# A change to a kernel

A Trainium2 kernel in Tile for eight cores. Each change is traced through the code before it is run; then its result is given, and at the end why.

## The inputs

From the reference program:

~~~python
kernel_name = 'mk_adaln_d1_jaxref_r8_efa4a6'
~~~

The reference program's inputs, by name, type and shape, before any split over the cores:

~~~text
L0_attn_x: bfloat16 [2, 1024, 256]
L0_attn_g_norm: bfloat16 [256]
L0_attn_Wq: bfloat16 [256, 2048]
L0_attn_Wkv: bfloat16 [256, 256]
L0_attn_Wout: bfloat16 [2048, 256]
L0_attn_g_out: bfloat16 [256]
L0_ffn_router_w: bfloat16 [8, 256]
L0_ffn_w1: bfloat16 [8, 352, 256]
L0_ffn_w2: bfloat16 [8, 256, 176]
L0_c: bfloat16 [2, 256]
L0_wmod: bfloat16 [256, 1536]
~~~

## The kernel

This version passes the check below.

~~~python
import concourse.tile as tile
import concourse.bass as bass
from concourse import mybir
from concourse.masks import make_identity
BF = mybir.dt.bfloat16
F16 = mybir.dt.float16
F32 = mybir.dt.float32
U32 = mybir.dt.uint32
AF = mybir.ActivationFunctionType
OP = mybir.AluOpType
AX = mybir.AxisListType
ET = mybir.EngineType
_ALL = ("core_a", "core_b", "hbm")
GROUPS = [list(range(8))]
def input_shard_spec():
    return {
        "L0_attn_x": (None, _ALL, None),
        "L0_ffn_w1": (_ALL, None, None),
        "L0_ffn_w2": (_ALL, None, None),
    }
def kernel(tc, ins, outs):
    nc = tc.nc
    from contextlib import ExitStack
    with ExitStack() as ctx:
        sb = ctx.enter_context(tc.sbuf_pool(name="sb", bufs=1))
        wk = ctx.enter_context(tc.sbuf_pool(name="wk", bufs=2))
        dram = ctx.enter_context(tc.tile_pool(name="dram", bufs=1, space=bass.MemoryType.DRAM))
        psS = ctx.enter_context(tc.psum_pool(name="psS", bufs=3))
        psO = ctx.enter_context(tc.psum_pool(name="psO", bufs=3))
        psM = ctx.enter_context(tc.psum_pool(name="psM", bufs=2))
        every = [sb.tile([128, 8, 258], F16, name=f"every{b}") for b in range(2)]
        W1 = sb.tile([128, 4, 1408], BF, name="W1")
        W2d = dram.tile([8, 2, 88, 256], BF, name="W2d")
        fall = [sb.tile([128, 8, 256], BF, name=f"fall{b}") for b in range(2)]
        ctx.enter_context(tc.manual_schedule(engines={ET.PE, ET.Activation, ET.DVE, ET.Pool, ET.SP}))
        cc = ctx.enter_context(tc.collective(
            replica_groups=GROUPS, sems=6,
            shared_outs=[every[0][:], every[1][:], W1[:], W2d[:], fall[0][:], fall[1][:]]))
        _body(tc, nc, ins, outs[0], sb, wk, psS, psO, psM, every, W1, W2d, fall, cc)
def _body(tc, nc, ins, out, sb, wk, psS, psO, psM, every, W1, W2d, fall, cc):
    x_d, wmod_d, c_d = ins["L0_attn_x"], ins["L0_wmod"], ins["L0_c"]
    V, S, G, PE = nc.vector, nc.scalar, nc.gpsimd, nc.tensor
    def pm(shape, dt=F32, name="pm"):
        return psM.tile(shape, dt, tag="pm", name=name)
    def pS(shape, dt=F32, name="s"):
        return psS.tile(shape, dt, tag="s", name=name)
    def pO(shape, dt=F32, name="o"):
        return psO.tile(shape, dt, tag="o", name=name)
    cT = sb.tile([128, 2, 2], BF, name="cT")
    for b in range(2):
        nc.sync.dma_start(out=cT[:, b, :], in_=c_d[b].rearrange("(k p) -> p k", p=128))
    x = sb.tile([128, 2, 256], BF, name="x")
    nc.scalar.dma_start(out=x[:], in_=x_d.rearrange("b p c -> p b c"))
    wm0 = sb.tile([128, 2, 512], BF, name="wm0")
    wmr = wmod_d.rearrange("(k p) n -> p k n", p=128)
    nc.sync.dma_start(out=wm0[:], in_=wmr[:, :, 0:512])
    gn = sb.tile([128, 2], BF, name="gn")
    nc.sync.dma_start(out=gn[:], in_=ins["L0_attn_g_norm"].rearrange("(k p) -> p k", p=128))
    wkv = sb.tile([128, 2, 256], BF, name="wkv")
    nc.sync.dma_start(out=wkv[:], in_=ins["L0_attn_Wkv"].rearrange("(k p) n -> p k n", p=128))
    wq = sb.tile([128, 2, 2048], BF, name="wq")
    wqr = ins["L0_attn_Wq"].rearrange("(k p) n -> p k n", p=128)
    for i in range(2):
        nc.sync.dma_start(out=wq[:, :, 1024 * i:1024 * i + 1024], in_=wqr[:, :, 1024 * i:1024 * i + 1024])
    w1o = sb.tile([88, 4, 256], BF, name="w1o")
    nc.sync.dma_start(out=w1o[:], in_=ins["L0_ffn_w1"][0].rearrange("(t p) c -> p t c", p=88))
    w2o = sb.tile([128, 2, 176], BF, name="w2o")
    nc.sync.dma_start(out=w2o[:], in_=ins["L0_ffn_w2"][0].rearrange("(t p) c -> p t c", p=128))
    rw8 = sb.tile([8, 256], BF, name="rw8")
    nc.sync.dma_start(out=rw8[:], in_=ins["L0_ffn_router_w"][:, :])
    gob = sb.tile([128, 256], BF, name="gob")
    nc.sync.dma_start(out=gob[:], in_=ins["L0_attn_g_out"][:].partition_broadcast(128))
    mhalf = sb.tile([128, 4], F32, name="mhalf")
    V.memset(mhalf[:], -0.5)
    dz = sb.tile([128, 512], BF, name="dz")
    V.memset(dz[:], 0.0)
    send = [sb.tile([128, 258], F16, name=f"send{b}") for b in range(2)]
    for b in range(2):
        V.memset(send[b][:, 256:258], 1.0)
    warm = sb.tile([128, 1], F32, name="warm")
    S.activation(out=warm[:], in_=dz[:, 0:1], func=AF.Tanh)
    idb = sb.tile([128, 128], BF, name="idb")
    make_identity(nc, idb[:])
    idh = sb.tile([128, 128], F16, name="idh")
    V.tensor_copy(idh[:], idb[:])
    iota8 = sb.tile([128, 8], F32, name="iota8")
    G.iota(iota8[:], [[1, 8]], base=0, channel_multiplier=0, allow_small_or_imprecise_dtypes=True)
    dps = pS([128, 512], name="dummy")
    def dummies(n, w=512):
        for _ in range(n):
            PE.matmul(dps[:, 0:w], dz[:, 0:128], dz[:, 0:w], start=True, stop=True)
    dummies(8)
    th = sb.tile([128, 2, 2], F32, name="th")
    S.activation(out=th[:], in_=cT[:], func=AF.Tanh, scale=0.5)
    chc = sb.tile([128, 2, 2], F32, name="chc")
    V.tensor_scalar(chc[:], cT[:], 0.5, None, OP.mult)
    sc = sb.tile([128, 2, 2], F16, name="sc")
    V.scalar_tensor_tensor(sc[:], th[:], 1.0, chc[:], OP.add, OP.mult)
    def stats(src, name):
        st = sb.tile([128, 6], F32, name="st_" + name)
        V.bn_stats(st[:], src)
        mv = sb.tile([128, 2], F32, name="mv_" + name)
        V.bn_aggr(mv[:], st[:])
        return mv
    def rsq(out_ap, src, eps, eng=V):
        n = src.shape[-1]
        e = wk.tile([128, n], F32, name="rsq_e", bufs=6)
        eng.tensor_scalar(e[:], src, eps, None, OP.add)
        G.tensor_tensor(out_ap, e[:], mhalf[:, 0:n], OP.pow)
    r1 = [sb.tile([128, 1], F32, name=f"r1_{b}") for b in range(2)]
    xc = [sb.tile([128, 256], F32, name=f"xc{b}") for b in range(2)]
    for b in range(2):
        mv = stats(x[:, b, :], f"h1_{b}")
        rsq(r1[b][:], mv[:, 1:2], 1e-5)
        V.tensor_scalar(xc[b][:], x[:, b, :], mv[:, 0:1], None, OP.subtract)
    gnf = sb.tile([128, 2], F32, name="gnf")
    V.tensor_copy(gnf[:], gn[:])
    def mod_mm(dst, b, w, col):
        for k in range(2):
            PE.matmul(dst, sc[:, b, k:k + 1].to_broadcast([128, 128]), w[:, k, col:col + dst.shape[-1]],
                      start=(k == 0), stop=(k == 1))
    CA = [None, None]
    SA = [None, None]
    for b in range(2):
        CA[b] = pO([128, 256], name=f"ca{b}")
        mod_mm(CA[b][:], b, wm0, 256)
        SA[b] = pO([128, 256], name=f"sa{b}") if b == 0 else pS([128, 256], name="sa1")
        mod_mm(SA[b][:], b, wm0, 0)
    dummies(5, 256)
    xnT = [sb.tile([128, 2, 128], F16, name=f"xnT{b}") for b in range(2)]
    epsk = [sb.tile([128, 1], F32, name=f"epsk{b}") for b in range(2)]
    epsq = [sb.tile([128, 1], F32, name=f"epsq{b}") for b in range(2)]
    r2 = [sb.tile([128, 1], F32, name=f"r2_{b}") for b in range(2)]
    def head_xn(b):
        z = sb.tile([128, 256], F32, name=f"z{b}")
        V.scalar_tensor_tensor(z[:], CA[b][:], 1.0, xc[b][:], OP.add, OP.mult)
        h = sb.tile([128, 256], F32, name=f"h{b}")
        hs = sb.tile([128, 1], F32, name=f"hs{b}")
        V.scalar_tensor_tensor(h[:], z[:], r1[b][:], SA[b][:], OP.mult, OP.add, accum_out=hs[:])
        V.tensor_scalar(hs[:], hs[:], 1.0 / 256, None, OP.mult)
        xn = sb.tile([128, 256], F16, name=f"xn{b}")
        V.tensor_scalar(xn[:], h[:], hs[:], None, OP.subtract)
        tp = pm([128, 2, 128], F16, name="xnT_ps")
        for k in range(2):
            PE.transpose(tp[:, k, :], xn[:, k * 128:(k + 1) * 128], idh[:])
        V.tensor_scalar(xnT[b][:, 0, :], tp[:, 0, :], gnf[:, 0:1], None, OP.mult)
        S.activation(out=xnT[b][:, 1, :], in_=tp[:, 1, :], func=AF.Copy, scale=gnf[:, 1:2])
        mv = stats(h[:], f"h2_{b}")
        rsq(r2[b][:], mv[:, 1:2], 1e-5)
        V.tensor_scalar(epsk[b][:], mv[:, 1:2], 1e-5, 6.25e-14, OP.add, OP.mult)
        V.tensor_scalar(epsq[b][:], mv[:, 1:2], 1e-5, 2.0 ** -12 * 1e-12, OP.add, OP.mult)
    def head_kv1(b):
        kv = pm([128, 256], name="kv_ps")
        for k in range(2):
            PE.matmul(kv[:], xnT[b][:, k, :], wkv[:, k, :], start=(k == 0), stop=(k == 1))
        sqk = sb.tile([128, 128], F32, name=f"sqk{b}")
        ssk = sb.tile([128, 1], F32, name=f"ssk{b}")
        S.activation(out=sqk[:], in_=kv[:, 0:128], func=AF.Square, scale=0.25, accum_out=ssk[:])
        rk = sb.tile([128, 1], F32, name=f"rk{b}")
        rsq(rk[:], ssk[:], epsk[b][:], G)
        V.tensor_scalar(send[b][:, 128:256], kv[:, 128:256], r2[b][:], None, OP.mult)
        return kv, rk
    def head_kv2(b, kv, rk):
        kn = sb.tile([128, 128], F16, name=f"kn{b}")
        V.tensor_scalar(kn[:], kv[:, 0:128], rk[:], None, OP.mult)
        kt = pm([128, 128], F16, name="kT_ps")
        PE.transpose(kt[:], kn[:], idh[:])
        V.tensor_copy(send[b][:, 0:128], kt[:])
    def head_send(b):
        cc.remote_dma_broadcast_einops(every[b][:], send[b][:], remote_sem=cc.sems[b], repeat="R p f -> S p R f")
        cc.wait_inc(cc.sems[b], 16, acquire=[every[b][:]])
    qT = [sb.tile([128, 16, 128], F16, name=f"qT{b}") for b in range(2)]
    def q_chunk(b, j, alloc):
        qp = alloc([128, 4, 128], name="q_ps")
        for k in range(2):
            PE.matmul(qp[:], xnT[b][:, k, :], wq[:, k, j * 512:(j + 1) * 512], start=(k == 0), stop=(k == 1))
        yield
        ss = wk.tile([128, 4], F32, name="ss", bufs=4)
        sq = wk.tile([128, 4, 128], F32, name="sq")
        for h in range(4):
            S.activation(out=sq[:, h, :], in_=qp[:, h, :], func=AF.Square, scale=0.25, accum_out=ss[:, h:h + 1])
            if h % 2 == 1:
                yield
        r = wk.tile([128, 4], F32, name="rq", bufs=4)
        rsq(r[:], ss[:], epsq[b][:], G)
        yield
        yield
        qn = wk.tile([128, 4, 128], F16, name="qn", bufs=3)
        V.tensor_tensor(qn[:], qp[:], r[:].unsqueeze(2).to_broadcast([128, 4, 128]), OP.mult)
        yield
        yield
        tp = pm([128, 4, 128], F16, name="qT_ps")
        for h in range(4):
            PE.transpose(tp[:, h, :], qn[:, h, :], idh[:])
        yield
        V.tensor_copy(qT[b][:, 4 * j:4 * j + 4, :], tp[:])
        yield
    def run(g, n=99):
        for _ in range(n):
            if next(g, 0) == 0:
                return
    head_xn(0)
    kvA = head_kv1(0)
    q0 = q_chunk(0, 0, pO)
    run(q0, 4)
    q1 = q_chunk(0, 1, pO)
    run(q1, 1)
    head_kv2(0, *kvA)
    head_send(0)
    run(q0)
    run(q1)
    head_xn(1)
    q2 = q_chunk(0, 2, pO)
    run(q2, 4)
    kvB = head_kv1(1)
    q3 = q_chunk(0, 3, pO)
    run(q3, 4)
    head_kv2(1, *kvB)
    head_send(1)
    run(q2)
    run(q3)
    wm1 = sb.tile([128, 2, 1024], BF, name="wm1")
    nc.sync.dma_start(out=wm1[:], in_=wmr[:, :, 512:1536])
    wo = sb.tile([128, 16, 256], BF, name="wo")
    nc.sync.dma_start(out=wo[:], in_=ins["L0_attn_Wout"].rearrange("(k p) n -> p k n", p=128))
    w1t = sb.tile([128, 2, 352], BF, name="w1t")
    w2t = sb.tile([88, 2, 256], BF, name="w2t")
    W2 = sb.tile([128, 11, 256], BF, name="W2")
    esel = sb.tile([128, 1408], F16, name="esel")
    wpad = [sb.tile([128, 128], F16, name=f"wpad{b}") for b in range(2)]
    rwT = sb.tile([128, 2, 8], BF, name="rwT")
    def expert_prep():
        p1 = pm([128, 2, 352], BF, name="w1_ps")
        for k in range(2):
            for t in range(4):
                PE.transpose(p1[:, k, t * 88:(t + 1) * 88], w1o[:, t, k * 128:(k + 1) * 128], idb[0:88, 0:88])
        yield
        V.tensor_copy(w1t[:], p1[:])
        p2 = pm([88, 2, 256], BF, name="w2_ps")
        for t in range(2):
            for hh in range(2):
                PE.transpose(p2[:, t, hh * 128:(hh + 1) * 128], w2o[:, hh, t * 88:(t + 1) * 88], idb[:])
        yield
        V.tensor_copy(w2t[:], p2[:])
        rt = pm([128, 2, 8], BF, name="rw_ps")
        for k in range(2):
            PE.transpose(rt[:, k, :], rw8[:, k * 128:(k + 1) * 128], idb[0:8, 0:8])
        yield
        V.tensor_copy(rwT[:], rt[:])
        cc.remote_dma_broadcast_einops(
            W1[:].rearrange("p a (r i) -> p a r i", r=8), w1t[:].rearrange("p k (a i) -> p (k a) i", a=2),
            remote_sem=cc.sems[2], repeat="R p a i -> S p a R i")
        cc.remote_dma_broadcast_einops(
            W2d[:], w2t[:], remote_sem=cc.sems[3], repeat="R p t h -> S R t p h")
        cc.wait_inc(cc.sems[2], 16, acquire=[W1[:]])
        cc.wait_inc(cc.sems[3], 16, acquire=[W2d[:]])
        nc.sync.dma_start(out=W2[:], in_=W2d[:].rearrange("r t p h -> (r t p) h").rearrange("(m q) h -> q m h", q=128))
        yield
    def esel_prep():
        for b in range(2):
            G.memset(wpad[b][:], 0.0)
        G.memset(esel[:], 1.0)
        yield
        yield
        G.affine_select(out=esel[:], in_=esel[:], pattern=[[1, 1408]], compare_op=OP.is_ge, fill=0.0, base=0, channel_multiplier=-176)
        yield
        yield
        G.affine_select(out=esel[:], in_=esel[:], pattern=[[-1, 1408]], compare_op=OP.is_ge, fill=0.0, base=175, channel_multiplier=176)
        yield
    G1 = sb.tile([128, 2, 256], F32, name="G1")
    CB = sb.tile([128, 2, 256], F32, name="CB")
    SB = sb.tile([128, 2, 256], F32, name="SB")
    GB = sb.tile([128, 2, 256], F32, name="GB")
    gof = sb.tile([128, 256], F32, name="gof")
    def floor_sign(dst, src):
        s = wk.tile([128, 256], F32, name="fs_s")
        G.tensor_scalar(s[:], src, 0.0, 2.0, OP.is_ge, OP.mult)
        yield
        G.tensor_scalar(s[:], s[:], -1.0, None, OP.add)
        yield
        a = wk.tile([128, 256], F32, name="fs_a")
        G.tensor_tensor(a[:], src, s[:], OP.mult)
        yield
        G.tensor_scalar(a[:], a[:], 0.25, None, OP.max)
        yield
        G.tensor_tensor(dst, a[:], s[:], OP.mult)
        yield
    def mod_late(b):
        gt = wk.tile([128, 256], F32, name="gt")
        m = pm([128, 512], name="m1")
        mod_mm(m[:], b, wm1, 0)
        yield
        S.activation(out=gt[:], in_=m[:, 0:256], func=AF.Copy)
        yield
        S.activation(out=SB[:, b, :], in_=m[:, 256:512], func=AF.Copy)
        yield from floor_sign(G1[:, b, :], gt[:])
        G.tensor_tensor(G1[:, b, :], G1[:, b, :], gof[:], OP.mult)
        gt = wk.tile([128, 256], F32, name="gt")
        m = pm([128, 512], name="m2")
        mod_mm(m[:], b, wm1, 512)
        yield
        S.activation(out=CB[:, b, :], in_=m[:, 0:256], func=AF.Copy, bias=1.0)
        yield
        S.activation(out=gt[:], in_=m[:, 256:512], func=AF.Copy)
        yield from floor_sign(GB[:, b, :], gt[:])
    OT = [sb.tile([128, 16, 128], F16, name=f"OT{b}") for b in range(2)]
    Y = [None, None]
    def outproj(b, heads):
        for h in heads:
            PE.matmul(Y[b][:], OT[b][:, h, :], wo[:, h, :], start=(h == 0), stop=(h == 15))
    def group_post(b, g, o):
        on = wk.tile([128, 4, 128], F16, name="on")
        for i in range(2):
            rl = wk.tile([128, 2, 1], F32, name="rl")
            V.reciprocal(rl[:], o[i][:, :, 128:129])
            V.tensor_tensor(on[:, 2 * i:2 * i + 2, :], o[i][:, :, 0:128], rl[:].to_broadcast([128, 2, 128]), OP.mult)
        yield
        yield
        tp = pm([128, 4, 128], F16, name="oT_ps")
        for h in range(4):
            PE.transpose(tp[:, h, :], on[:, h, :], idh[:])
        yield
        V.tensor_copy(OT[b][:, 4 * g:4 * g + 4, :], tp[:])
        yield
        if b == 1:
            if g == 0:
                Y[1] = pm([128, 256], name="y_ps1")
            outproj(1, range(4 * g, 4 * g + 4))
            yield
    X1 = sb.tile([128, 2, 256], F32, name="X1")
    hT = [sb.tile([128, 2, 128], F16, name=f"hT{b}") for b in range(2)]
    wT = [sb.tile([128, 128], F16, name=f"wT{b}") for b in range(2)]
    def post_ln(b):
        y = Y[b]
        mv = stats(y[:], f"o1_{b}")
        r = sb.tile([128, 1], F32, name=f"ro1_{b}")
        rsq(r[:], mv[:, 1:2], 1e-5)
        t = wk.tile([128, 256], F32, name="t_o")
        V.scalar_tensor_tensor(t[:], y[:], mv[:, 0:1], G1[:, b, :], OP.subtract, OP.mult)
        yield
        yield
        V.scalar_tensor_tensor(X1[:, b, :], t[:], r[:], x[:, b, :], OP.mult, OP.add)
        mv2 = stats(X1[:, b, :], f"o2_{b}")
        rr = sb.tile([128, 1], F32, name=f"ro2_{b}")
        rsq(rr[:], mv2[:, 1:2], 1e-5)
        t2 = wk.tile([128, 256], F32, name="t_o2")
        V.scalar_tensor_tensor(t2[:], X1[:, b, :], mv2[:, 0:1], CB[:, b, :], OP.subtract, OP.mult)
        yield
        yield
        h = wk.tile([128, 256], F16, name="h_o")
        V.scalar_tensor_tensor(h[:], t2[:], rr[:], SB[:, b, :], OP.mult, OP.add)
        yield
        tp = pm([128, 2, 128], F16, name="hT_ps")
        for k in range(2):
            PE.transpose(tp[:, k, :], h[:, k * 128:(k + 1) * 128], idh[:])
        yield
        S.activation(out=hT[b][:], in_=tp[:], func=AF.Copy)
        yield
    def router(b):
        lp = pm([128, 8], name="lg_ps")
        for k in range(2):
            PE.matmul(lp[:], hT[b][:, k, :], rwT[:, k, :], start=(k == 0), stop=(k == 1))
        yield
        lg = wk.tile([128, 8], F32, name="lg")
        V.tensor_copy(lg[:], lp[:])
        m8 = wk.tile([128, 8], F32, name="m8")
        i8 = wk.tile([128, 8], U32, name="i8")
        V.max_with_indices(m8[:], i8[:], lg[:])
        d = wk.tile([128, 1], F32, name="dlt")
        V.tensor_tensor(d[:], m8[:, 0:1], m8[:, 1:2], OP.subtract)
        i8f = wk.tile([128, 2], F32, name="i8f")
        V.tensor_copy(i8f[:], i8[:, 0:2])
        yield
        tt = wk.tile([128, 1], F32, name="tt")
        S.activation(out=tt[:], in_=d[:], func=AF.Tanh, scale=0.5)
        yield
        pp = wk.tile([128, 2], F32, name="pp")
        V.tensor_scalar(pp[:, 0:1], tt[:], 0.25, 0.25, OP.mult, OP.add)
        V.tensor_scalar(pp[:, 1:2], tt[:], -0.25, 0.25, OP.mult, OP.add)
        wa = wk.tile([128, 8], F32, name="wa")
        V.tensor_scalar(wa[:], iota8[:], i8f[:, 0:1], pp[:, 0:1], OP.is_equal, OP.mult)
        wb = wk.tile([128, 8], F32, name="wb")
        V.tensor_scalar(wb[:], iota8[:], i8f[:, 1:2], pp[:, 1:2], OP.is_equal, OP.mult)
        V.tensor_tensor(wpad[b][:, 0:8], wa[:], wb[:], OP.add)
        yield
        wp = pm([128, 128], F16, name="wT_ps")
        PE.transpose(wp[:], wpad[b][:], idh[:])
        V.tensor_copy(wT[b][:], wp[:])
        yield
    act = [sb.tile([128, 11, 128], BF, name=f"act{b}") for b in range(2)]
    def moe_gu(b, m0, n):
        gp = pS([128, 4, 128], name="g_ps")
        for i in range(n):
            for k in range(2):
                PE.matmul(gp[:, i, :], W1[:, 2 * k, (m0 + i) * 128:(m0 + i + 1) * 128], hT[b][:, k, :],
                          start=(k == 0 and i == 0), stop=(k == 1 and i == n - 1), skip_group_check=True)
        t = wk.tile([128, 4, 128], F32, name="mt", bufs=3)
        S.activation(out=t[:, 0:n, :], in_=gp[:, 0:n, :], func=AF.Tanh, scale=0.5)
        up = pS([128, 4, 128], name="u_ps")
        for i in range(n):
            for k in range(2):
                PE.matmul(up[:, i, :], W1[:, 2 * k + 1, (m0 + i) * 128:(m0 + i + 1) * 128], hT[b][:, k, :],
                          start=(k == 0 and i == 0), stop=(k == 1 and i == n - 1), skip_group_check=True)
        return gp, up, t
    def moe_w(b, m0, n, gp, up, t):
        wp = pO([128, 4, 128], name="w_ps")
        for i in range(n):
            PE.matmul(wp[:, i, :], esel[:, (m0 + i) * 128:(m0 + i + 1) * 128], wT[b][:],
                      start=(i == 0), stop=(i == n - 1), skip_group_check=True)
        s1 = wk.tile([128, 4, 128], BF, name="s1", bufs=3)
        V.scalar_tensor_tensor(s1[:, 0:n, :], t[:, 0:n, :], 1.0, gp[:, 0:n, :], OP.add, OP.mult)
        wr = wk.tile([128, 4, 128], BF, name="wr", bufs=3)
        S.activation(out=wr[:, 0:n, :], in_=wp[:, 0:n, :], func=AF.Copy)
        u1 = wk.tile([128, 4, 128], BF, name="u1", bufs=3)
        V.tensor_tensor(u1[:, 0:n, :], up[:, 0:n, :], wr[:, 0:n, :], OP.mult)
        V.tensor_tensor(act[b][:, m0:m0 + n, :], s1[:, 0:n, :], u1[:, 0:n, :], OP.mult)
    CH = [(0, 4), (4, 4), (8, 3)]
    def down(b):
        y2 = pO([128, 256], name="y2_ps")
        for m in range(11):
            PE.matmul(y2[:], act[b][:, m, :], W2[:, m, :], start=(m == 0), stop=(m == 10))
        t = wk.tile([128, 256], F32, name="t_f")
        V.tensor_tensor(t[:], y2[:], GB[:, b, :], OP.mult)
        fin = sb.tile([128, 256], BF, name=f"fin{b}")
        V.tensor_tensor(fin[:], t[:], X1[:, b, :], OP.add)
        cc.remote_dma_broadcast_einops(fall[b][:], fin[:], remote_sem=cc.sems[4 + b], repeat="R p f -> S p R f")
        cc.wait_inc(cc.sems[4 + b], 16, acquire=[fall[b][:]])
        nc.sync.dma_start(out=out[b].rearrange("(r p) c -> p r c", p=128), in_=fall[b][:])
    steps = [(b, g, kb) for b in range(2) for g in range(4) for kb in range(8)]
    N = len(steps)
    P = [None] * N
    def qk(i):
        b, g, kb = steps[i]
        s = pS([128, 4, 128], name="s")
        PE.matmul(s[:], every[b][:, kb, 0:128], qT[b][:, 4 * g:4 * g + 4, :], start=True, stop=True)
        p = wk.tile([128, 4, 128], BF, name="p", bufs=4)
        S.activation(out=p[:], in_=s[:], func=AF.Exp)
        P[i] = p
    def chain(*gs):
        for g in gs:
            yield from g
    def post_a():
        Y[0] = pm([128, 256], name="y_ps0")
        for q in range(4):
            outproj(0, range(4 * q, 4 * q + 4))
            yield
        yield from post_ln(0)
        yield from router(0)
    V.tensor_copy(gof[:], gob[:])
    starts = {
        0: [chain(expert_prep(), q_chunk(1, 0, pm), q_chunk(1, 1, pm), q_chunk(1, 2, pm), q_chunk(1, 3, pm))],
        3: [esel_prep()],
        12: [chain(mod_late(0), mod_late(1))],
        36: [post_a()],
    }
    active = []
    qk(0)
    qk(1)
    o = None
    for i in range(N):
        b, g, kb = steps[i]
        if i + 2 < N:
            qk(i + 2)
        if kb == 0:
            o = [pO([128, 2, 129], name=f"o{j}") for j in range(2)]
        for h in range(4):
            PE.matmul(o[h // 2][:, h % 2, :], P[i][:, h, :], every[b][:, kb, 128:257],
                      start=(kb == 0 and h % 2 == 0), stop=(kb == 7 and h % 2 == 1), skip_group_check=True)
        if kb == 7:
            active.insert(0, group_post(b, g, o))
        active += starts.get(i, [])
        for f in list(active):
            if next(f, 0) == 0:
                active.remove(f)
    fl = chain(*active, post_ln(1))
    for m0, n in CH:
        a = moe_gu(0, m0, n)
        run(fl, 4)
        moe_w(0, m0, n, *a)
        run(fl, 2)
    down(0)
    run(fl)
    rt = router(1)
    for m0, n in CH:
        run(rt, 2)
        a = moe_gu(1, m0, n)
        if m0 == 0:
            run(rt)
        moe_w(1, m0, n, *a)
    down(1)
~~~

## The check

Each version is built for the chip and then run in the instruction-level simulator with its race detector on. The run must end, and the outputs must be finite and agree with the reference within bounds. A version can fail by a data race, a semaphore race, a deadlock, NaN or inf, wrong values, a read of memory that it has not written, or a refusal by the build. The simulator fills memory that was never written with NaN and refuses most reads of bytes that still belong to an earlier tile. Tile gives a tile its slot at its first write; tiles of one tag take their slots in the order in which the code first writes them, while other ready work may be reordered; a deadlock over slots is found when the kernel is built.

## Change 1, to the kernel above

~~~diff
--- before.py
+++ after.py
@@ -46,11 +46,10 @@
         return psS.tile(shape, dt, tag="s", name=name)
     def pO(shape, dt=F32, name="o"):
         return psO.tile(shape, dt, tag="o", name=name)
+    x = sb.tile([128, 2, 256], BF, name="x")
+    nc.sync.dma_start(out=x[:], in_=x_d.rearrange("b p c -> p b c"))
     cT = sb.tile([128, 2, 2], BF, name="cT")
-    for b in range(2):
-        nc.sync.dma_start(out=cT[:, b, :], in_=c_d[b].rearrange("(k p) -> p k", p=128))
-    x = sb.tile([128, 2, 256], BF, name="x")
-    nc.scalar.dma_start(out=x[:], in_=x_d.rearrange("b p c -> p b c"))
+    nc.scalar.dma_start(out=cT[:], in_=c_d.rearrange("b (k p) -> p b k", p=128))
     wm0 = sb.tile([128, 2, 512], BF, name="wm0")
     wmr = wmod_d.rearrange("(k p) n -> p k n", p=128)
     nc.sync.dma_start(out=wm0[:], in_=wmr[:, :, 0:512])
@@ -70,10 +69,10 @@
     nc.sync.dma_start(out=rw8[:], in_=ins["L0_ffn_router_w"][:, :])
     gob = sb.tile([128, 256], BF, name="gob")
     nc.sync.dma_start(out=gob[:], in_=ins["L0_attn_g_out"][:].partition_broadcast(128))
+    dz = sb.tile([128, 512], BF, name="dz")
+    V.memset(dz[:], 0.0)
     mhalf = sb.tile([128, 4], F32, name="mhalf")
     V.memset(mhalf[:], -0.5)
-    dz = sb.tile([128, 512], BF, name="dz")
-    V.memset(dz[:], 0.0)
     send = [sb.tile([128, 258], F16, name=f"send{b}") for b in range(2)]
     for b in range(2):
         V.memset(send[b][:, 256:258], 1.0)
@@ -89,32 +88,32 @@
     def dummies(n, w=512):
         for _ in range(n):
             PE.matmul(dps[:, 0:w], dz[:, 0:128], dz[:, 0:w], start=True, stop=True)
-    dummies(8)
+    dummies(6)
+    def stats(src, name):
+        st = sb.tile([128, 6], F32, name="st_" + name)
+        V.bn_stats(st[:], src)
+        mv = sb.tile([128, 2], F32, name="mv_" + name)
+        V.bn_aggr(mv[:], st[:])
+        return mv
+    def rsq(out_ap, src, eps):
+        n = src.shape[-1]
+        e = wk.tile([128, n], F32, name="rsq_e", bufs=6)
+        V.tensor_scalar(e[:], src, eps, None, OP.add)
+        G.tensor_tensor(out_ap, e[:], mhalf[:, 0:n], OP.pow)
+    r1 = [sb.tile([128, 1], F32, name=f"r1_{b}") for b in range(2)]
+    xc = [sb.tile([128, 256], F32, name=f"xc{b}") for b in range(2)]
+    def x_stats(b):
+        mv = stats(x[:, b, :], f"h1_{b}")
+        rsq(r1[b][:], mv[:, 1:2], 1e-5)
+        return mv
+    mv = x_stats(0)
     th = sb.tile([128, 2, 2], F32, name="th")
     S.activation(out=th[:], in_=cT[:], func=AF.Tanh, scale=0.5)
     chc = sb.tile([128, 2, 2], F32, name="chc")
     V.tensor_scalar(chc[:], cT[:], 0.5, None, OP.mult)
     sc = sb.tile([128, 2, 2], F16, name="sc")
     V.scalar_tensor_tensor(sc[:], th[:], 1.0, chc[:], OP.add, OP.mult)
-    def stats(src, name):
-        st = sb.tile([128, 6], F32, name="st_" + name)
-        V.bn_stats(st[:], src)
-        mv = sb.tile([128, 2], F32, name="mv_" + name)
-        V.bn_aggr(mv[:], st[:])
-        return mv
-    def rsq(out_ap, src, eps, eng=V):
-        n = src.shape[-1]
-        e = wk.tile([128, n], F32, name="rsq_e", bufs=6)
-        eng.tensor_scalar(e[:], src, eps, None, OP.add)
-        G.tensor_tensor(out_ap, e[:], mhalf[:, 0:n], OP.pow)
-    r1 = [sb.tile([128, 1], F32, name=f"r1_{b}") for b in range(2)]
-    xc = [sb.tile([128, 256], F32, name=f"xc{b}") for b in range(2)]
-    for b in range(2):
-        mv = stats(x[:, b, :], f"h1_{b}")
-        rsq(r1[b][:], mv[:, 1:2], 1e-5)
-        V.tensor_scalar(xc[b][:], x[:, b, :], mv[:, 0:1], None, OP.subtract)
-    gnf = sb.tile([128, 2], F32, name="gnf")
-    V.tensor_copy(gnf[:], gn[:])
+    V.tensor_scalar(xc[0][:], x[:, 0, :], mv[:, 0:1], None, OP.subtract)
     def mod_mm(dst, b, w, col):
         for k in range(2):
             PE.matmul(dst, sc[:, b, k:k + 1].to_broadcast([128, 128]), w[:, k, col:col + dst.shape[-1]],
@@ -126,63 +125,70 @@
         mod_mm(CA[b][:], b, wm0, 256)
         SA[b] = pO([128, 256], name=f"sa{b}") if b == 0 else pS([128, 256], name="sa1")
         mod_mm(SA[b][:], b, wm0, 0)
-    dummies(5, 256)
-    xnT = [sb.tile([128, 2, 128], F16, name=f"xnT{b}") for b in range(2)]
+    dummies(6, 256)
+    xnT = [[sb.tile([128, 128], F16, name=f"xnT{b}{k}") for k in range(2)] for b in range(2)]
     epsk = [sb.tile([128, 1], F32, name=f"epsk{b}") for b in range(2)]
     epsq = [sb.tile([128, 1], F32, name=f"epsq{b}") for b in range(2)]
     r2 = [sb.tile([128, 1], F32, name=f"r2_{b}") for b in range(2)]
-    def head_xn(b):
-        z = sb.tile([128, 256], F32, name=f"z{b}")
-        V.scalar_tensor_tensor(z[:], CA[b][:], 1.0, xc[b][:], OP.add, OP.mult)
-        h = sb.tile([128, 256], F32, name=f"h{b}")
-        hs = sb.tile([128, 1], F32, name=f"hs{b}")
-        V.scalar_tensor_tensor(h[:], z[:], r1[b][:], SA[b][:], OP.mult, OP.add, accum_out=hs[:])
-        V.tensor_scalar(hs[:], hs[:], 1.0 / 256, None, OP.mult)
-        xn = sb.tile([128, 256], F16, name=f"xn{b}")
-        V.tensor_scalar(xn[:], h[:], hs[:], None, OP.subtract)
+    z = [sb.tile([128, 256], F32, name=f"z{b}") for b in range(2)]
+    hh = [sb.tile([128, 256], F32, name=f"h{b}") for b in range(2)]
+    hs = [sb.tile([128, 1], F32, name=f"hs{b}") for b in range(2)]
+    xn = [sb.tile([128, 256], F16, name=f"xn{b}") for b in range(2)]
+    def z_op(b):
+        V.scalar_tensor_tensor(z[b][:], CA[b][:], 1.0, xc[b][:], OP.add, OP.mult)
+    def h_op(b):
+        V.scalar_tensor_tensor(hh[b][:], z[b][:], r1[b][:], SA[b][:], OP.mult, OP.add, accum_out=hs[b][:])
+    def hs_op(b):
+        V.tensor_scalar(hs[b][:], hs[b][:], 1.0 / 256, None, OP.mult)
+    def xn_op(b):
+        V.tensor_scalar(xn[b][:], hh[b][:], hs[b][:], None, OP.subtract)
+    gnf = sb.tile([128, 2], F32, name="gnf")
+    def xnT_op(b):
         tp = pm([128, 2, 128], F16, name="xnT_ps")
         for k in range(2):
-            PE.transpose(tp[:, k, :], xn[:, k * 128:(k + 1) * 128], idh[:])
-        V.tensor_scalar(xnT[b][:, 0, :], tp[:, 0, :], gnf[:, 0:1], None, OP.mult)
-        S.activation(out=xnT[b][:, 1, :], in_=tp[:, 1, :], func=AF.Copy, scale=gnf[:, 1:2])
-        mv = stats(h[:], f"h2_{b}")
+            PE.transpose(tp[:, k, :], xn[b][:, k * 128:(k + 1) * 128], idh[:])
+        V.tensor_scalar(xnT[b][0][:], tp[:, 0, :], gnf[:, 0:1], None, OP.mult)
+        S.activation(out=xnT[b][1][:], in_=tp[:, 1, :], func=AF.Copy, scale=gnf[:, 1:2])
+    def h_stats(b):
+        mv = stats(hh[b][:], f"h2_{b}")
         rsq(r2[b][:], mv[:, 1:2], 1e-5)
         V.tensor_scalar(epsk[b][:], mv[:, 1:2], 1e-5, 6.25e-14, OP.add, OP.mult)
         V.tensor_scalar(epsq[b][:], mv[:, 1:2], 1e-5, 2.0 ** -12 * 1e-12, OP.add, OP.mult)
-    def head_kv1(b):
-        kv = pm([128, 256], name="kv_ps")
-        for k in range(2):
-            PE.matmul(kv[:], xnT[b][:, k, :], wkv[:, k, :], start=(k == 0), stop=(k == 1))
+    KV = [None, None]
+    RK = [sb.tile([128, 1], F32, name=f"rk{b}") for b in range(2)]
+    ssk = [sb.tile([128, 1], F32, name=f"ssk{b}") for b in range(2)]
+    kn = [sb.tile([128, 128], F16, name=f"kn{b}") for b in range(2)]
+    def kv_mm(b):
+        KV[b] = pm([128, 256], name="kv_ps")
+        for k in range(2):
+            PE.matmul(KV[b][:], xnT[b][k][:], wkv[:, k, :], start=(k == 0), stop=(k == 1))
         sqk = sb.tile([128, 128], F32, name=f"sqk{b}")
-        ssk = sb.tile([128, 1], F32, name=f"ssk{b}")
-        S.activation(out=sqk[:], in_=kv[:, 0:128], func=AF.Square, scale=0.25, accum_out=ssk[:])
-        rk = sb.tile([128, 1], F32, name=f"rk{b}")
-        rsq(rk[:], ssk[:], epsk[b][:], G)
-        V.tensor_scalar(send[b][:, 128:256], kv[:, 128:256], r2[b][:], None, OP.mult)
-        return kv, rk
-    def head_kv2(b, kv, rk):
-        kn = sb.tile([128, 128], F16, name=f"kn{b}")
-        V.tensor_scalar(kn[:], kv[:, 0:128], rk[:], None, OP.mult)
+        S.activation(out=sqk[:], in_=KV[b][:, 0:128], func=AF.Square, scale=0.25, accum_out=ssk[b][:])
+    def v_op(b):
+        V.tensor_scalar(send[b][:, 128:256], KV[b][:, 128:256], r2[b][:], None, OP.mult)
+    def kn_op(b):
+        V.tensor_scalar(kn[b][:], KV[b][:, 0:128], RK[b][:], None, OP.mult)
+    def kT_op(b):
         kt = pm([128, 128], F16, name="kT_ps")
-        PE.transpose(kt[:], kn[:], idh[:])
+        PE.transpose(kt[:], kn[b][:], idh[:])
         V.tensor_copy(send[b][:, 0:128], kt[:])
     def head_send(b):
         cc.remote_dma_broadcast_einops(every[b][:], send[b][:], remote_sem=cc.sems[b], repeat="R p f -> S p R f")
         cc.wait_inc(cc.sems[b], 16, acquire=[every[b][:]])
-    qT = [sb.tile([128, 16, 128], F16, name=f"qT{b}") for b in range(2)]
-    def q_chunk(b, j, alloc):
+    qT = [[sb.tile([128, 4, 128], F16, name=f"qT{b}{j}") for j in range(4)] for b in range(2)]
+    def q_mm(b, j, alloc):
         qp = alloc([128, 4, 128], name="q_ps")
         for k in range(2):
-            PE.matmul(qp[:], xnT[b][:, k, :], wq[:, k, j * 512:(j + 1) * 512], start=(k == 0), stop=(k == 1))
-        yield
+            PE.matmul(qp[:], xnT[b][k][:], wq[:, k, j * 512:(j + 1) * 512], start=(k == 0), stop=(k == 1))
+        return qp
+    def q_rest(b, j, qp):
+        sq = wk.tile([128, 4, 128], BF, name="sq")
+        S.activation(out=sq[:], in_=qp[:], func=AF.Square, scale=0.25)
         ss = wk.tile([128, 4], F32, name="ss", bufs=4)
-        sq = wk.tile([128, 4, 128], F32, name="sq")
-        for h in range(4):
-            S.activation(out=sq[:, h, :], in_=qp[:, h, :], func=AF.Square, scale=0.25, accum_out=ss[:, h:h + 1])
-            if h % 2 == 1:
-                yield
+        V.tensor_reduce(ss[:], sq[:], axis=AX.X, op=OP.add)
         r = wk.tile([128, 4], F32, name="rq", bufs=4)
-        rsq(r[:], ss[:], epsq[b][:], G)
+        rsq(r[:], ss[:], epsq[b][:])
+        yield
         yield
         yield
         qn = wk.tile([128, 4, 128], F16, name="qn", bufs=3)
@@ -193,36 +199,74 @@
         for h in range(4):
             PE.transpose(tp[:, h, :], qn[:, h, :], idh[:])
         yield
-        V.tensor_copy(qT[b][:, 4 * j:4 * j + 4, :], tp[:])
-        yield
+        V.tensor_copy(qT[b][j][:], tp[:])
+        yield
+    def q_chunk(b, j):
+        qp = q_mm(b, j, pm)
+        yield
+        yield from q_rest(b, j, qp)
     def run(g, n=99):
         for _ in range(n):
             if next(g, 0) == 0:
                 return
-    head_xn(0)
-    kvA = head_kv1(0)
-    q0 = q_chunk(0, 0, pO)
-    run(q0, 4)
-    q1 = q_chunk(0, 1, pO)
-    run(q1, 1)
-    head_kv2(0, *kvA)
+    z_op(0)
+    mv = x_stats(1)
+    h_op(0)
+    V.tensor_copy(gnf[:], gn[:])
+    hs_op(0)
+    V.tensor_scalar(xc[1][:], x[:, 1, :], mv[:, 0:1], None, OP.subtract)
+    xn_op(0)
+    z_op(1)
+    xnT_op(0)
+    h_stats(0)
+    kv_mm(0)
+    q0 = q_mm(0, 0, pS)
+    ss = sb.tile([128, 4], F32, name="ss0")
+    sq = sb.tile([128, 4, 128], BF, name="sq0")
+    rq = sb.tile([128, 4], F32, name="rq0")
+    qn = sb.tile([128, 4, 128], F16, name="qn0")
+    for h in range(4):
+        S.activation(out=sq[:, h, :], in_=q0[:, h, :], func=AF.Square, scale=0.25, accum_out=ss[:, h:h + 1])
+    h_op(1)
+    rsq(RK[0][:], ssk[0][:], epsk[0][:])
+    v_op(0)
+    hs_op(1)
+    kn_op(0)
+    kT_op(0)
     head_send(0)
-    run(q0)
-    run(q1)
-    head_xn(1)
-    q2 = q_chunk(0, 2, pO)
-    run(q2, 4)
-    kvB = head_kv1(1)
-    q3 = q_chunk(0, 3, pO)
-    run(q3, 4)
-    head_kv2(1, *kvB)
-    head_send(1)
-    run(q2)
-    run(q3)
+    q1 = q_mm(0, 1, pO)
+    for i in range(2):
+        rsq(rq[:, 2 * i:2 * i + 2], ss[:, 2 * i:2 * i + 2], epsq[0][:])
+    xn_op(1)
+    qt0 = pm([128, 4, 128], F16, name="qT_ps")
+    dummies(4, 256)
+    for i in range(2):
+        V.tensor_tensor(qn[:, 2 * i:2 * i + 2, :], q0[:, 2 * i:2 * i + 2, :],
+                        rq[:, 2 * i:2 * i + 2].unsqueeze(2).to_broadcast([128, 2, 128]), OP.mult)
+        for h in range(2 * i, 2 * i + 2):
+            PE.transpose(qt0[:, h, :], qn[:, h, :], idh[:])
+    V.tensor_copy(qT[0][0][:], qt0[:])
     wm1 = sb.tile([128, 2, 1024], BF, name="wm1")
+    V.memset(wm1[0:1, 0, 0:1], 0.0)
     nc.sync.dma_start(out=wm1[:], in_=wmr[:, :, 512:1536])
+    def head_b():
+        xnT_op(1)
+        yield
+        h_stats(1)
+        yield
+        kv_mm(1)
+        yield
+        rsq(RK[1][:], ssk[1][:], epsk[1][:])
+        v_op(1)
+        yield
+        kn_op(1)
+        yield
+        kT_op(1)
+        head_send(1)
+        V.memset(wo[0:1, 0, 0:1], 0.0)
+        nc.sync.dma_start(out=wo[:], in_=ins["L0_attn_Wout"].rearrange("(k p) n -> p k n", p=128))
+        yield
     wo = sb.tile([128, 16, 256], BF, name="wo")
-    nc.sync.dma_start(out=wo[:], in_=ins["L0_attn_Wout"].rearrange("(k p) n -> p k n", p=128))
     w1t = sb.tile([128, 2, 352], BF, name="w1t")
     w2t = sb.tile([88, 2, 256], BF, name="w2t")
     W2 = sb.tile([128, 11, 256], BF, name="W2")
@@ -273,36 +317,27 @@
     GB = sb.tile([128, 2, 256], F32, name="GB")
     gof = sb.tile([128, 256], F32, name="gof")
     def floor_sign(dst, src):
+        u = wk.tile([128, 256], F32, name="fs_u")
+        V.tensor_scalar(u[:], src, -0.25, 0.25, OP.max, OP.min)
         s = wk.tile([128, 256], F32, name="fs_s")
-        G.tensor_scalar(s[:], src, 0.0, 2.0, OP.is_ge, OP.mult)
-        yield
-        G.tensor_scalar(s[:], s[:], -1.0, None, OP.add)
-        yield
-        a = wk.tile([128, 256], F32, name="fs_a")
-        G.tensor_tensor(a[:], src, s[:], OP.mult)
-        yield
-        G.tensor_scalar(a[:], a[:], 0.25, None, OP.max)
-        yield
-        G.tensor_tensor(dst, a[:], s[:], OP.mult)
+        V.tensor_scalar(s[:], src, 0.0, 0.5, OP.is_ge, OP.mult)
+        yield
+        V.tensor_tensor(u[:], src, u[:], OP.subtract)
+        yield
+        V.scalar_tensor_tensor(dst, s[:], -0.25, u[:], OP.add, OP.add)
         yield
     def mod_late(b):
-        gt = wk.tile([128, 256], F32, name="gt")
         m = pm([128, 512], name="m1")
         mod_mm(m[:], b, wm1, 0)
         yield
-        S.activation(out=gt[:], in_=m[:, 0:256], func=AF.Copy)
-        yield
         S.activation(out=SB[:, b, :], in_=m[:, 256:512], func=AF.Copy)
-        yield from floor_sign(G1[:, b, :], gt[:])
+        yield from floor_sign(G1[:, b, :], m[:, 0:256])
         G.tensor_tensor(G1[:, b, :], G1[:, b, :], gof[:], OP.mult)
-        gt = wk.tile([128, 256], F32, name="gt")
         m = pm([128, 512], name="m2")
         mod_mm(m[:], b, wm1, 512)
         yield
         S.activation(out=CB[:, b, :], in_=m[:, 0:256], func=AF.Copy, bias=1.0)
-        yield
-        S.activation(out=gt[:], in_=m[:, 256:512], func=AF.Copy)
-        yield from floor_sign(GB[:, b, :], gt[:])
+        yield from floor_sign(GB[:, b, :], m[:, 256:512])
     OT = [sb.tile([128, 16, 128], F16, name=f"OT{b}") for b in range(2)]
     Y = [None, None]
     def outproj(b, heads):
@@ -322,11 +357,6 @@
         yield
         V.tensor_copy(OT[b][:, 4 * g:4 * g + 4, :], tp[:])
         yield
-        if b == 1:
-            if g == 0:
-                Y[1] = pm([128, 256], name="y_ps1")
-            outproj(1, range(4 * g, 4 * g + 4))
-            yield
     X1 = sb.tile([128, 2, 256], F32, name="X1")
     hT = [sb.tile([128, 2, 128], F16, name=f"hT{b}") for b in range(2)]
     wT = [sb.tile([128, 128], F16, name=f"wT{b}") for b in range(2)]
@@ -361,64 +391,85 @@
         for k in range(2):
             PE.matmul(lp[:], hT[b][:, k, :], rwT[:, k, :], start=(k == 0), stop=(k == 1))
         yield
-        lg = wk.tile([128, 8], F32, name="lg")
-        V.tensor_copy(lg[:], lp[:])
         m8 = wk.tile([128, 8], F32, name="m8")
         i8 = wk.tile([128, 8], U32, name="i8")
-        V.max_with_indices(m8[:], i8[:], lg[:])
+        V.max_with_indices(m8[:], i8[:], lp[:])
         d = wk.tile([128, 1], F32, name="dlt")
         V.tensor_tensor(d[:], m8[:, 0:1], m8[:, 1:2], OP.subtract)
         i8f = wk.tile([128, 2], F32, name="i8f")
         V.tensor_copy(i8f[:], i8[:, 0:2])
-        yield
         tt = wk.tile([128, 1], F32, name="tt")
         S.activation(out=tt[:], in_=d[:], func=AF.Tanh, scale=0.5)
         yield
-        pp = wk.tile([128, 2], F32, name="pp")
-        V.tensor_scalar(pp[:, 0:1], tt[:], 0.25, 0.25, OP.mult, OP.add)
-        V.tensor_scalar(pp[:, 1:2], tt[:], -0.25, 0.25, OP.mult, OP.add)
-        wa = wk.tile([128, 8], F32, name="wa")
-        V.tensor_scalar(wa[:], iota8[:], i8f[:, 0:1], pp[:, 0:1], OP.is_equal, OP.mult)
-        wb = wk.tile([128, 8], F32, name="wb")
-        V.tensor_scalar(wb[:], iota8[:], i8f[:, 1:2], pp[:, 1:2], OP.is_equal, OP.mult)
-        V.tensor_tensor(wpad[b][:, 0:8], wa[:], wb[:], OP.add)
+        e1 = wk.tile([128, 8], F32, name="e1")
+        V.tensor_scalar(e1[:], iota8[:], i8f[:, 0:1], 0.25, OP.is_equal, OP.mult)
+        e2 = wk.tile([128, 8], F32, name="e2")
+        V.tensor_scalar(e2[:], iota8[:], i8f[:, 1:2], 0.25, OP.is_equal, OP.mult)
+        ed = wk.tile([128, 8], F32, name="ed")
+        V.tensor_tensor(ed[:], e1[:], e2[:], OP.subtract)
+        es = wk.tile([128, 8], F32, name="es")
+        V.tensor_tensor(es[:], e1[:], e2[:], OP.add)
+        V.scalar_tensor_tensor(wpad[b][:, 0:8], ed[:], tt[:], es[:], OP.mult, OP.add)
         yield
         wp = pm([128, 128], F16, name="wT_ps")
         PE.transpose(wp[:], wpad[b][:], idh[:])
         V.tensor_copy(wT[b][:], wp[:])
         yield
     act = [sb.tile([128, 11, 128], BF, name=f"act{b}") for b in range(2)]
-    def moe_gu(b, m0, n):
-        gp = pS([128, 4, 128], name="g_ps")
-        for i in range(n):
-            for k in range(2):
-                PE.matmul(gp[:, i, :], W1[:, 2 * k, (m0 + i) * 128:(m0 + i + 1) * 128], hT[b][:, k, :],
-                          start=(k == 0 and i == 0), stop=(k == 1 and i == n - 1), skip_group_check=True)
+    wr = sb.tile([128, 11, 128], BF, name="wr")
+    def moe_a():
+        for m0, n in CH:
+            wp = pm([128, 4, 128], name="w_ps")
+            for i in range(n):
+                PE.matmul(wp[:, i, :], esel[:, (m0 + i) * 128:(m0 + i + 1) * 128], wT[0][:],
+                          start=(i == 0), stop=(i == n - 1), skip_group_check=True)
+            S.activation(out=wr[:, m0:m0 + n, :], in_=wp[:, 0:n, :], func=AF.Copy)
+            for j0 in range(m0, m0 + n, 2):
+                c = min(2, m0 + n - j0)
+                gu = pm([128, 2, 2, 128], name="gu_ps")
+                for a in range(2):
+                    for i in range(c):
+                        for k in range(2):
+                            PE.matmul(gu[:, a, i, :], W1[:, 2 * k + a, (j0 + i) * 128:(j0 + i + 1) * 128], hT[0][:, k, :],
+                                      start=(k == 0 and i == 0 and a == 0), stop=(k == 1 and i == c - 1 and a == 1),
+                                      skip_group_check=True)
+                yield
+                t = wk.tile([128, 2, 128], F32, name="ta", bufs=3)
+                S.activation(out=t[:, 0:c, :], in_=gu[:, 0, 0:c, :], func=AF.Tanh, scale=0.5)
+                s1 = wk.tile([128, 2, 128], BF, name="sa_", bufs=3)
+                V.scalar_tensor_tensor(s1[:, 0:c, :], t[:, 0:c, :], 1.0, gu[:, 0, 0:c, :], OP.add, OP.mult)
+                yield
+                u1 = wk.tile([128, 2, 128], BF, name="ua_", bufs=3)
+                V.tensor_tensor(u1[:, 0:c, :], gu[:, 1, 0:c, :], wr[:, j0:j0 + c, :], OP.mult)
+                V.tensor_tensor(act[0][:, j0:j0 + c, :], s1[:, 0:c, :], u1[:, 0:c, :], OP.mult)
+    CH = [(0, 4), (4, 4), (8, 3)]
+    def moe_gu(b, m0, n, alloc_g, alloc_u):
+        gp = alloc_g([128, 4, 128], name="g_ps")
+        up = alloc_u([128, 4, 128], name="u_ps")
+        for a, dst in enumerate((gp, up)):
+            for i in range(n):
+                for k in range(2):
+                    PE.matmul(dst[:, i, :], W1[:, 2 * k + a, (m0 + i) * 128:(m0 + i + 1) * 128], hT[b][:, k, :],
+                              start=(k == 0 and i == 0), stop=(k == 1 and i == n - 1), skip_group_check=True)
         t = wk.tile([128, 4, 128], F32, name="mt", bufs=3)
         S.activation(out=t[:, 0:n, :], in_=gp[:, 0:n, :], func=AF.Tanh, scale=0.5)
-        up = pS([128, 4, 128], name="u_ps")
-        for i in range(n):
-            for k in range(2):
-                PE.matmul(up[:, i, :], W1[:, 2 * k + 1, (m0 + i) * 128:(m0 + i + 1) * 128], hT[b][:, k, :],
-                          start=(k == 0 and i == 0), stop=(k == 1 and i == n - 1), skip_group_check=True)
         return gp, up, t
-    def moe_w(b, m0, n, gp, up, t):
-        wp = pO([128, 4, 128], name="w_ps")
+    def moe_s(m0, n, gp, up, t):
+        s1 = wk.tile([128, 4, 128], F32, name="s1", bufs=3)
+        V.scalar_tensor_tensor(s1[:, 0:n, :], t[:, 0:n, :], 1.0, gp[:, 0:n, :], OP.add, OP.mult)
+        m1 = wk.tile([128, 4, 128], BF, name="m1_", bufs=3)
+        V.tensor_tensor(m1[:, 0:n, :], s1[:, 0:n, :], up[:, 0:n, :], OP.mult)
+        return m1
+    def moe_w(b, m0, n, alloc):
+        wp = alloc([128, 4, 128], name="w_ps")
         for i in range(n):
             PE.matmul(wp[:, i, :], esel[:, (m0 + i) * 128:(m0 + i + 1) * 128], wT[b][:],
                       start=(i == 0), stop=(i == n - 1), skip_group_check=True)
-        s1 = wk.tile([128, 4, 128], BF, name="s1", bufs=3)
-        V.scalar_tensor_tensor(s1[:, 0:n, :], t[:, 0:n, :], 1.0, gp[:, 0:n, :], OP.add, OP.mult)
-        wr = wk.tile([128, 4, 128], BF, name="wr", bufs=3)
-        S.activation(out=wr[:, 0:n, :], in_=wp[:, 0:n, :], func=AF.Copy)
-        u1 = wk.tile([128, 4, 128], BF, name="u1", bufs=3)
-        V.tensor_tensor(u1[:, 0:n, :], up[:, 0:n, :], wr[:, 0:n, :], OP.mult)
-        V.tensor_tensor(act[b][:, m0:m0 + n, :], s1[:, 0:n, :], u1[:, 0:n, :], OP.mult)
-    CH = [(0, 4), (4, 4), (8, 3)]
-    def down(b):
-        y2 = pO([128, 256], name="y2_ps")
-        for m in range(11):
+        return wp
+    def down_mm(b, y2, m0, n):
+        for m in range(m0, m0 + n):
             PE.matmul(y2[:], act[b][:, m, :], W2[:, m, :], start=(m == 0), stop=(m == 10))
+    def fin_op(b, y2):
         t = wk.tile([128, 256], F32, name="t_f")
         V.tensor_tensor(t[:], y2[:], GB[:, b, :], OP.mult)
         fin = sb.tile([128, 256], BF, name=f"fin{b}")
@@ -432,7 +483,7 @@
     def qk(i):
         b, g, kb = steps[i]
         s = pS([128, 4, 128], name="s")
-        PE.matmul(s[:], every[b][:, kb, 0:128], qT[b][:, 4 * g:4 * g + 4, :], start=True, stop=True)
+        PE.matmul(s[:], every[b][:, kb, 0:128], qT[b][g][:], start=True, stop=True)
         p = wk.tile([128, 4, 128], BF, name="p", bufs=4)
         S.activation(out=p[:], in_=s[:], func=AF.Exp)
         P[i] = p
@@ -446,11 +497,14 @@
             yield
         yield from post_ln(0)
         yield from router(0)
+        yield from moe_a()
+    q1r = q_rest(0, 1, q1)
+    run(q1r, 2)
     V.tensor_copy(gof[:], gob[:])
     starts = {
-        0: [chain(expert_prep(), q_chunk(1, 0, pm), q_chunk(1, 1, pm), q_chunk(1, 2, pm), q_chunk(1, 3, pm))],
-        3: [esel_prep()],
-        12: [chain(mod_late(0), mod_late(1))],
+        0: [chain(q1r, *(q_chunk(*bj) for bj in ((0, 2), (0, 3), (1, 0), (1, 1), (1, 2), (1, 3)))), head_b()],
+        10: [esel_prep()],
+        14: [chain(expert_prep(), mod_late(0), mod_late(1))],
         36: [post_a()],
     }
     active = []
@@ -472,19 +526,41 @@
         for f in list(active):
             if next(f, 0) == 0:
                 active.remove(f)
-    fl = chain(*active, post_ln(1))
+    last, *others = active
+    for f in others:
+        run(f)
+    Y[1] = pO([128, 256], name="y_ps1")
+    outproj(1, range(12))
+    run(last)
+    outproj(1, range(12, 16))
+    y2 = pS([128, 256], name="y2_ps")
+    ln = post_ln(1)
+    run(ln, 1)
+    down_mm(0, y2, 0, 11)
+    run(ln, 2)
+    fin_op(0, y2)
+    dps2 = pS([128, 512], name="dummy2")
+    for _ in range(5):
+        PE.matmul(dps2[:], dz[:, 0:128], dz[:], start=True, stop=True)
+    run(ln)
+    rt = router(1)
+    run(rt, 1)
+    al = [(pS, pS), (pO, pO), (pS, pO)]
+    gus = []
+    ms = []
+    for c, (m0, n) in enumerate(CH):
+        gus.append(moe_gu(1, m0, n, *al[c]))
+        if c == 0:
+            run(rt, 2)
+            ms.append(moe_s(m0, n, *gus[0]))
+    run(rt)
+    wps = []
+    y2 = pS([128, 256], name="y2_ps")
+    for c, (m0, n) in enumerate(CH):
+        if c:
+            ms.append(moe_s(m0, n, *gus[c]))
+        wps.append(moe_w(1, m0, n, pm))
+        V.tensor_tensor(act[1][:, m0:m0 + n, :], ms[c][:, 0:n, :], wps[c][:, 0:n, :], OP.mult)
     for m0, n in CH:
-        a = moe_gu(0, m0, n)
-        run(fl, 4)
-        moe_w(0, m0, n, *a)
-        run(fl, 2)
-    down(0)
-    run(fl)
-    rt = router(1)
-    for m0, n in CH:
-        run(rt, 2)
-        a = moe_gu(1, m0, n)
-        if m0 == 0:
-            run(rt)
-        moe_w(1, m0, n, *a)
-    down(1)
+        down_mm(1, y2, m0, n)
+    fin_op(1, y2)
~~~

### Trace

1. Hunks in order:
 - Loads: `x` moves to the sync queue. `cT` becomes one scalar-queue DMA with `"b (k p) -> p b k"`. `dz` and `mhalf` swap.
 - Head: `stats`/`rsq` move up. `rsq` always adds on V. `xc` and `gnf` are written later. There are 6, 6 and 4 dummies.
 - `xnT`, `qT` are split per k and per j. Head ops become small functions. q0 is a pS tile and q1 a pO tile.
 - One-element memsets precede the `wm1` and `wo` loads. `head_b` becomes a generator.
 - `floor_sign` runs on V straight from PSUM. `mod_late` drops `gt`.
 - `group_post` loses its outproj. The router reads `lp` in PSUM.
 - New `moe_a` on tag pm, new `moe_s`, `down_mm`, `fin_op`; `moe_w` is rewritten. `starts` and the tail are rewritten.

2. `cT` load: the source steps are p:1, b:256, k:128, and b,k fold to one run of 4 with step 128. The destination is [128,4] contiguous. The same bytes `cT[p,b,k]` result.

3. Are head values written before their reads? `xc[0]` is written before `z_op(0)`; `xc[1]` follows `x_stats(1)` and precedes `z_op(1)`. `V.tensor_copy(gnf[:], gn[:])` precedes `xnT_op(0)`. `h_stats(0)` writes `epsk`, `epsq`, `r2` before `rsq(RK[0]...)`, `v_op(0)` and the `rq` halves. `mhalf[:, 0:n]` covers n = 1, 2, 4. Every name is bound; `wo` and `CH`, closed over by `head_b` and `moe_a`, are assigned before either generator first runs.

4. Head PSUM slots. psS (3): `dummy`, `sa1`, q0; the next is `qk(0)`, after `h_op(1)` and the last dummies. psO (3): ca0, sa0, ca1, then q1 after `z_op(0)` frees ca0. psM (2): xnT0, kv0, kT0 (xnT0 read already), qt0 (kv0 read by `kn_op(0)`). All releases are emitted earlier.

5. Does `qT` arrive before `qk` reads it? `q1r` has done 2 yields before the loop. Trip 0: third yield; trip 1: qn; trip 3: transposes; trip 4: copy. `qk(8)` is issued at trip 6. Later chunks begin at 5, 13, 21, 29, 37, 45 and copy at +7: 12, 20, 28, 36, 44, 52. Their first reads come at trips 14, 22, 30, 38, 46, 54. Each is ahead. `every[1]` is sent at trip 5 and first read at trip 30, behind `cc.wait_inc(cc.sems[b], 16, acquire=[every[b][:]])`.

6. psO in the loop: q1 is last read by qn at trip 1, beside o0 and o1: three slots. At trip 7 `group_post` reads both o tiles before trip 8 allocates new ones.

7. Can the two pm slots deadlock? Spans by trip:
 - head_b: xnT1 0, kv1 2–4, kT1 5.
 - q chunks: q_ps c to c+4, qT_ps c+6 to c+7.
 - group_post: oT at 9–10, 17–18, 25–26, and so on.
 - expert_prep: 14–15, 15–16, 16–17. mod_late: 18–20, 22–24, 26–28, 30–32.
 - post_a: y_ps0 36–40, hT 45–46, lp 47–48, wT 50.
 
 Trip 17 has three: q_ps(0,3) and rt are live when oT's transposes are emitted first. The next V instruction is qn, which frees q_ps and depends only on earlier PE work and on G's pow. PE waits for it, and no V work in between needs the later PE instructions, so no cycle arises. At 22 q and m2 fill both, and m2 goes at 24, before oT at 25. At 37–40 y_ps0 and q(1,2) fill both; y is last read at 40, before oT at 41. At 49 lp has gone.

8. `moe_a`: at trip 51 qT_ps(1,3) is live; w_ps is taken and released by the S copy, then gu. At 53 `u1` frees gu before the next gu. gu pairs fall at 51, 53, 55, 57, 59, 61; the last (c = 1) ends at 63. At 57 oT takes the free slot, and the old gu is freed by `u1` before the new one is written. So after trip 63 only the last group_post is active, and `last, *others = active` leaves others empty.

9. Accumulation in gu: [2,2,128] fp32 is 2048 bytes, one bank. One start is at a=0, i=0, k=0. The Trainium skill's PSUM page says `first_mm` clears the written-bits of the whole bank, so later disjoint columns overwrite on k=0 and add on k=1. `W1` index 2k+a matches the old 2k and 2k+1.

10. Tail slots. pO: y_ps1 is last read in the first step of `post_ln(1)`; g1, u1, u2 then take three. pS: y2(0) is freed by `fin_op(0)` and dummy2 by its matmuls; g0, u0, g2 take three. The second y2 is first written in the last loop, after `moe_s` for chunk 0 freed g0 and u0. w_ps are three on two pm slots, each freed by its `act[1]` multiply before the third.

11. Values. `floor_sign`: src−clip(src) plus ±0.25 gives src beyond 0.25 and ±0.25 within, equal to sign·max(|src|, 0.25). Router: 0.25(1+tt) and 0.25(1−tt) as before. Squares kept in BF are summed into F32 `ss`; rounding averages out over 128 terms. Reordering s1·up·w is the same product.

12. Operand rules. No V op takes two PSUM tensors: `floor_sign` has src with SBUF `u`, `moe_s` has gp with t and s1 with up, and `fin_op` has y2 with GB. G sees no PSUM: `rsq` adds on V and G's pow has SBUF operands. Is `V.max_with_indices(m8[:], i8[:], lp[:])` from PSUM legal? VectorE reads PSUM at any dtype, and the PSUM page excepts this match pair from the one-PSUM-input rule. The row is 8 long, as before.

13. S and V both read m1 (SB copy and clip), one bank. Concurrent reads would collide, but Tile's same-bank tracking orders two engines on one tensor; the same holds for gu and kv.

14. Semaphores: each of sems 0–5 gets one broadcast and one wait of 16. `W1` and `W2d` are acquired at trip 17, read from 51 on. `wo` is loaded at trip 5 after its memset, same tile and tracked; outproj first reads it at 36. `wpad` is cleared at trip 10, filled at 49.

15. Space: `wr` adds 2816 bytes, `s1` grows, while `gt`, `fs_a` and half of `sq` go. Growth is small.

16. No fault is found. The riskiest new access is pm at trip 17, closed by qn being the next V instruction; second is `max_with_indices` on `lp`, closed by the engine's PSUM read right. The forecast is a pass.

Verdict before the run: it passes the check (chance of passing: 84 in 100).

### Result

The version passed the check.

## Why change 1 passed

A near version read memory that it had not written, or went out of bounds:

~~~text
concourse.bass_interp.WorkerFailure: Worker process crashed during simulation: 1 (exit code 1), 2 (exit code 1), 3 (exit code 1), 4 (exit code 1), 5 (exit code 1), 6 (exit code 1), 7 (exit code 1), 8 (exit code 1)
Worker 1 raised RuntimeError: Attempt to read data for sbuf tensor qT01_231 (id: 65) accessed memory that's uninitialized
(The other workers' errors are in this exception's `raised`, and on stderr.)
~~~

From that version to this one:

~~~diff
--- before.py
+++ after.py
@@ -499,8 +499,10 @@
         yield from router(0)
         yield from moe_a()
+    q1r = q_rest(0, 1, q1)
+    run(q1r, 2)
     V.tensor_copy(gof[:], gob[:])
     starts = {
-        0: [q_rest(0, 1, q1), head_b()],
-        8: [chain(*(q_chunk(*bj) for bj in ((0, 2), (0, 3), (1, 0), (1, 1), (1, 2), (1, 3)))), esel_prep()],
+        0: [chain(q1r, *(q_chunk(*bj) for bj in ((0, 2), (0, 3), (1, 0), (1, 1), (1, 2), (1, 3)))), head_b()],
+        10: [esel_prep()],
         14: [chain(expert_prep(), mod_late(0), mod_late(1))],
         36: [post_a()],
~~~

The deciding place is when `qT[0][1]` is written; the later chunks have the same margin of two trips. Program order fixes what a read sees here: a read emitted before any write finds unwritten bytes (the message). `qk(i + 2)` stands at the top of each trip, ahead of the generators, so `qk(8)`, the first step with g = 1, is emitted at trip 6. `q_rest` reaches `V.tensor_copy(qT[b][j][:], tp[:])` on its seventh `next`.

Here `run(q1r, 2)` spends two before the loop, so trip 0 makes the third and the copy falls at trip 4, two trips ahead. The near version put `q_rest(0, 1, q1)` fresh into `starts[0]`: the seventh `next` comes at trip 6, after `qk(8)` has already been emitted. That is the "uninitialized" read of `qT01_231`.

The near version also began the remaining chunks at trip 8. Chunk (0, 2) would copy on its eighth `next`, at trip 15, while `qk(16)` is emitted at trip 14; not run that far. Here they are chained behind `q1r`, begin at trip 5, and that copy falls at 12.

On a chip. No chip run of this version is shown, and a pass in the simulator leaves that open.

The trace in hindsight. Step 5 decided it; its begins 5 to 45, copies 12 to 52 and reads 14 to 54 recount correctly. Step 16 ranked pm at trip 17 as riskiest, whereas the near failure sat in step 5's margin.

False in step 14: "`W1` and `W2d` are acquired at trip 17, read from 51 on". `W2d` is read at trip 17, by the `W2` load right after the waits, which `acquire=[W2d[:]]` orders; only `W1` is first read at 51.

False in step 15: "`wr` adds 2816 bytes". It replaces three buffers of 1024 bytes, 3072, so it saves 256. `fs_a` is replaced by the equal `fs_u`.

Step 11's averaging of BF rounding was a guess; the result shows only that the outputs stay within bounds for these inputs. It settles the slot and `lp` doubts for this check.

To carry over. When a generator stepped once per loop trip produces a tile that a look-ahead call reads, count its `next` calls up to the write and compare that trip with the trip that emits the first read, including which comes first within a trip.
